# A change to a kernel

A Trainium2 kernel in Tile. Each change is traced through the code before it is run; then its result is given, and at the end why.

## The reference

~~~python
import numpy as np
import jax
import jax.numpy as jnp
def _softmax(x, axis=-1):
    return jax.nn.softmax(x, axis=axis)
def _gelu(x):
    return jax.nn.gelu(x, approximate=True)
def _silu(x):
    return jax.nn.silu(x)
def _sigmoid(x):
    return jax.nn.sigmoid(x)
def _layernorm(x, axis=-1, eps=1e-05):
    m = jnp.mean(x, axis=axis, keepdims=True)
    v = jnp.var(x, axis=axis, keepdims=True)
    return (x - m) / jnp.sqrt(v + eps)
def _scatter_add(tgt, idx, src, axis=0):
    return tgt.at[idx].add(src)
def _segment_sum(src, seg, n):
    return jax.ops.segment_sum(src, seg, n)
kernel_name = 'mk_macaron_d1_jaxref_r4_c5503c'
def setup_inputs(seed: int=0):
    np.random.seed(seed)
    _w = jnp.asarray
    def _L0_attn_setup():
        import jax, jax.numpy as jnp
        import numpy as np
        from jax import lax
        BLOCK_LEN = 128
        NEG_INF = -1000000000.0
        key = jax.random.key(seed)
        ks = jax.random.split(key, 8)
        N, L, Dm = (2, 2048, 1024)
        W, H, dh = (256, 16, 64)
        s = lambda fan: 1.0 / np.sqrt(fan)
        return {'inputs': jax.random.normal(ks[0], (N, L, Dm), jnp.float32), 'conv_w': jax.random.normal(ks[1], (3, Dm, 3 * W), jnp.float32) * s(3 * Dm), 'conv_b': jnp.zeros((3 * W,), jnp.float32), 'wq': jax.random.normal(ks[2], (W, H, dh), jnp.float32) * s(W), 'bq': jnp.zeros((H, dh), jnp.float32), 'wk': jax.random.normal(ks[3], (W, H, dh), jnp.float32) * s(W), 'bk': jnp.zeros((H, dh), jnp.float32), 'wv': jax.random.normal(ks[4], (W, H, dh), jnp.float32) * s(W), 'bv': jnp.zeros((H, dh), jnp.float32), 'wo': jax.random.normal(ks[5], (H, dh, W), jnp.float32) * s(H * dh), 'bo': jnp.zeros((W,), jnp.float32), 'proj_w': jax.random.normal(ks[6], (W, Dm), jnp.float32) * s(W), 'proj_b': jnp.zeros((Dm,), jnp.float32)}
    _L0_attn_in = _L0_attn_setup()
    def _L0_ffn_setup():
        import jax, jax.numpy as jnp
        import numpy as np
        @jax.custom_vjp
        def ste_sign(w):
            return jnp.sign(w)
        def _ste_fwd(w):
            return (jnp.sign(w), w)
        def _ste_bwd(w, g):
            mask = ((w > -1) & (w < 1)).astype(g.dtype)
            return (g * mask,)
        ste_sign.defvjp(_ste_fwd, _ste_bwd)
        key = jax.random.key(seed)
        k = jax.random.split(key, 6)
        B, S, H, O, E = (4, 512, 1024, 1024, 8)
        return {'x': jax.random.normal(k[0], (B, S, H), dtype=jnp.float32), 'weight': jax.random.normal(k[1], (O, H), dtype=jnp.float32) * 0.02, 'bias': jax.random.normal(k[2], (O,), dtype=jnp.float32) * 0.02, 'gate_w': jax.random.normal(k[3], (E, H), dtype=jnp.float32) * 0.02, 'in_channel_scale': jax.random.normal(k[4], (E, H), dtype=jnp.float32), 'out_channel_scale': jax.random.normal(k[5], (E, O), dtype=jnp.float32)}
    _L0_ffn_in = _L0_ffn_setup()
    _d = {'L0_attn_inputs': _L0_attn_in['inputs'], 'L0_attn_conv_w': _L0_attn_in['conv_w'], 'L0_attn_conv_b': _L0_attn_in['conv_b'], 'L0_attn_wq': _L0_attn_in['wq'], 'L0_attn_bq': _L0_attn_in['bq'], 'L0_attn_wk': _L0_attn_in['wk'], 'L0_attn_bk': _L0_attn_in['bk'], 'L0_attn_wv': _L0_attn_in['wv'], 'L0_attn_bv': _L0_attn_in['bv'], 'L0_attn_wo': _L0_attn_in['wo'], 'L0_attn_bo': _L0_attn_in['bo'], 'L0_attn_proj_w': _L0_attn_in['proj_w'], 'L0_attn_proj_b': _L0_attn_in['proj_b'], 'L0_ffn_weight': _L0_ffn_in['weight'], 'L0_ffn_bias': _L0_ffn_in['bias'], 'L0_ffn_gate_w': _L0_ffn_in['gate_w'], 'L0_ffn_in_channel_scale': _L0_ffn_in['in_channel_scale'], 'L0_ffn_out_channel_scale': _L0_ffn_in['out_channel_scale']}
    _x0 = _d['L0_attn_inputs']
    _d['L0_attn_inputs'] = jax.random.normal(jax.random.fold_in(jax.random.key(seed), 1), (1, 2048, 1024), dtype=_x0.dtype)
    del _x0
    return _d
def reference(L0_attn_inputs, L0_attn_conv_w, L0_attn_conv_b, L0_attn_wq, L0_attn_bq, L0_attn_wk, L0_attn_bk, L0_attn_wv, L0_attn_bv, L0_attn_wo, L0_attn_bo, L0_attn_proj_w, L0_attn_proj_b, L0_ffn_weight, L0_ffn_bias, L0_ffn_gate_w, L0_ffn_in_channel_scale, L0_ffn_out_channel_scale):
    def _L0_attn_ref(inputs, conv_w, conv_b, wq, bq, wk, bk, wv, bv, wo, bo, proj_w, proj_b):
        import jax, jax.numpy as jnp
        import numpy as np
        from jax import lax
        BLOCK_LEN = 128
        NEG_INF = -1000000000.0
        N, L, Dm = inputs.shape
        x = lax.conv_general_dilated(inputs, conv_w, window_strides=(1,), padding='SAME', dimension_numbers=('NWC', 'WIO', 'NWC')) + conv_b
        q, k, v = jnp.split(x, 3, axis=-1)
        W_ = q.shape[-1]
        nb = L // BLOCK_LEN
        q = q.reshape(N * nb, BLOCK_LEN, W_)
        k = k.reshape(N * nb, BLOCK_LEN, W_)
        v = v.reshape(N * nb, BLOCK_LEN, W_)
        dh = wq.shape[-1]
        qh = jnp.einsum('btd,dhe->bthe', q, wq) + bq
        kh = jnp.einsum('btd,dhe->bthe', k, wk) + bk
        vh = jnp.einsum('btd,dhe->bthe', v, wv) + bv
        scale = 1.0 / jnp.sqrt(jnp.asarray(dh, qh.dtype))
        scores = jnp.einsum('bqhe,bkhe->bhqk', qh * scale, kh)
        causal = jnp.tril(jnp.ones((BLOCK_LEN, BLOCK_LEN), bool))
        scores = jnp.where(causal, scores, NEG_INF)
        p = jax.nn.softmax(scores, axis=-1)
        o = jnp.einsum('bhqk,bkhe->bqhe', p, vh)
        o = jnp.einsum('bqhe,hed->bqd', o, wo) + bo
        o = o.reshape(N, L, W_)
        return o @ proj_w + proj_b
    def _L0_ffn_ref(x, weight, bias, gate_w, in_channel_scale, out_channel_scale):
        import jax, jax.numpy as jnp
        import numpy as np
        @jax.custom_vjp
        def ste_sign(w):
            return jnp.sign(w)
        def _ste_fwd(w):
            return (jnp.sign(w), w)
        def _ste_bwd(w, g):
            mask = ((w > -1) & (w < 1)).astype(g.dtype)
            return (g * mask,)
        ste_sign.defvjp(_ste_fwd, _ste_bwd)
        B, S, H = x.shape
        xf = x.reshape(-1, H)
        router_logits = xf @ gate_w.T
        routing = jax.nn.softmax(router_logits.astype(jnp.float32), axis=1).astype(x.dtype)
        in_scale = routing @ in_channel_scale
        out_scale = routing @ out_channel_scale
        wb = ste_sign(weight)
        out = xf * in_scale @ wb.T * out_scale + bias
        return out.reshape(B, S, -1)
    x = L0_attn_inputs
    x = x + 0.5 * _L0_ffn_ref(_layernorm(x, axis=-1), L0_ffn_weight, L0_ffn_bias, L0_ffn_gate_w, L0_ffn_in_channel_scale, L0_ffn_out_channel_scale)
    x = x + _L0_attn_ref(_layernorm(x, axis=-1), L0_attn_conv_w, L0_attn_conv_b, L0_attn_wq, L0_attn_bq, L0_attn_wk, L0_attn_bk, L0_attn_wv, L0_attn_bv, L0_attn_wo, L0_attn_bo, L0_attn_proj_w, L0_attn_proj_b)
    x = x + 0.5 * _L0_ffn_ref(_layernorm(x, axis=-1), L0_ffn_weight, L0_ffn_bias, L0_ffn_gate_w, L0_ffn_in_channel_scale, L0_ffn_out_channel_scale)
    return x
_drawn_inputs = setup_inputs
def setup_inputs(seed=0):
    import zlib
    import numpy as np
    out = dict(_drawn_inputs(seed))
    spreads = {'L0_attn_conv_b': (0.0, 0.1),
     'L0_attn_bq': (0.0, 0.8),
     'L0_attn_bk': (0.0, 0.8),
     'L0_attn_bv': (0.0, 0.1),
     'L0_attn_bo': (0.0, 0.1),
     'L0_attn_proj_b': (0.0, 0.1)}
    factors = {'L0_ffn_bias': 8.0}
    for name, (base, spread) in spreads.items():
        noise = np.random.default_rng([zlib.crc32(name.encode()), seed]).standard_normal(out[name].shape)
        drawn = base * np.exp(spread * noise) if base else spread * noise
        out[name] = jnp.asarray(drawn.astype(out[name].dtype))
    for name, factor in factors.items():
        out[name] = (out[name] * factor).astype(out[name].dtype)
    return out
~~~

## The kernel

This version passes the check below.

~~~python
from contextlib import ExitStack
import concourse.bass as bass
import concourse.tile as tile
from concourse import mybir
from concourse.bass import ds, ts
from concourse.masks import make_identity
from concourse._compat import with_exitstack
F32 = mybir.dt.float32
F32R = mybir.dt.float32r
DRAM = bass.MemoryType.DRAM
AF = mybir.ActivationFunctionType
ALU = mybir.AluOpType
AX = mybir.AxisListType
PSUM = bass.MemoryType.PSUM
P = 128
NB = 512
EPS = 1e-5
NEG_INF = -1.0e9
@with_exitstack
def kernel_body(
    ctx: ExitStack,
    tc: tile.TileContext,
    x: bass.AP,
    conv_w: bass.AP,
    conv_b: bass.AP,
    wq: bass.AP,
    bq: bass.AP,
    wk: bass.AP,
    bk: bass.AP,
    wv: bass.AP,
    bv: bass.AP,
    wo: bass.AP,
    bo: bass.AP,
    proj_w: bass.AP,
    proj_b: bass.AP,
    weight_t: bass.AP,
    bias: bass.AP,
    gate_t: bass.AP,
    ics: bass.AP,
    ocs: bass.AP,
    out: bass.AP,
):
    nc = tc.nc
    T, D = x.shape
    E = ics.shape[0]
    W, HE = wq.shape
    DH = 64
    NT = T // P
    DC = D // P
    NW = conv_w.shape[0]
    WC = W // P
    NHP = HE // P
    NG = T // NB
    BPG = NB // P
    NH2 = D // NB
    QC = 32
    QSCALE = 1.0 / (DH**0.5)
    def pool(stack, name, bufs, **kw):
        return stack.enter_context(tc.tile_pool(name=name, bufs=bufs, reuse_waits="tile", **kw))
    const = pool(ctx, "const", 1)
    spill = pool(ctx, "spill", 1, space=DRAM)
    small = pool(ctx, "small", 4)
    banks = {n: pool(ctx, f"ps_{n}", 2, space=PSUM) for n in ("mm", "acc", "tr", "sm")}
    def bank(kind, shape, name):
        return banks[kind].tile(shape, F32, name=name, tag=kind)
    fw = pool(ctx, "fw", 1)
    sw = fw.tile([P, DC, D], F32R, name="sw")
    tables = fw.tile([8 * E, D], F32R, name="tables")
    hbias = fw.tile([P, D], F32, name="hbias")
    b1 = ctx.enter_context(ExitStack())
    cwp = pool(b1, "cwp", 6)
    up = pool(b1, "up", 1)
    vp05 = pool(b1, "vp05", 1)
    tf = b1.enter_context(ExitStack())
    xlp = pool(tf, "xlp", 1, side="right")
    vsp = pool(tf, "vsp", 1, side="right")
    ring = b1.enter_context(ExitStack())
    xring = pool(ring, "xring", 6, side="right")
    xwp = pool(ring, "xwp", 3, side="right")
    xnp = pool(ring, "xnp", 2, side="right")
    x1 = {}
    def load_x(t):
        x1[t] = xring.tile([P, D], F32, name=f"x1_{t}", tag="x1")
        nc.sync.dma_start(out=x1[t], in_=x[ts(t, P), :])
    raws = []
    for n in range(DC):
        if n in (0, 2, 6):
            load_x(len(x1))
        raw = cwp.tile([P, D], F32, name=f"raw_{n}", tag="cw")
        nc.sync.dma_start(out=raw, in_=weight_t[ts(n, P), :])
        raws.append(raw)
    load_x(len(x1))
    def pin(ins):
        tc.keep_in_program_order(ins)
    ident = const.tile([P, P], F32, name="ident")
    make_identity(nc, ident)
    nhalf = const.tile([P, 1], F32, name="nhalf")
    nc.gpsimd.memset(nhalf, -0.5)
    gate_sb = const.tile([P, DC, QC], F32, name="gate_sb")
    nc.gpsimd.memset(gate_sb, 0.0)
    nc.scalar.dma_start(out=gate_sb[:, :, 0:E], in_=gate_t.rearrange("(c p) e -> p c e", p=P))
    fold = const.tile([P, E], F32, name="fold")
    lower = const.tile([8 * E, 1], F32, name="lower")
    sides = const.tile([8 * E, 1], F32, name="sides")
    def small_constants():
        nc.vector.tensor_copy(fold, ident[:, 0:E])
        for j in range(1, 4):
            nc.vector.tensor_tensor(fold, fold, ident[:, ds(j * QC, E)], ALU.add)
        half = ident[0 : 8 * E, 0 : 8 * E].rearrange("p (g h j) -> p g h j", g=2, h=2)[:, :, 1, :]
        nc.vector.tensor_reduce(lower, half, AX.XY, ALU.add)
        nc.vector.tensor_scalar(sides, lower, -2.0, 1.0, ALU.mult, ALU.add)
    def table_loads(tmp):
        raw = tmp.tile([8 * E, 2, D], F32, name="tables_raw", tag="y")[:, 0, :]
        for n, src in enumerate((ics, ocs)):
            nc.gpsimd.dma_start(
                out=raw[ts(n, 4 * E), :], in_=src.unsqueeze(0).broadcast_to([4, E, D])
            )
        return raw
    def table_terms(tmp, raw):
        upper = tmp.tile([8 * E, 2, D], F32R, name="tables_upper", tag="y")[:, 0, :]
        nc.scalar.copy(upper, raw)
        pin(nc.vector.tensor_scalar(raw, raw, lower, None, ALU.mult))
        nc.vector.scalar_tensor_tensor(tables, upper.bitcast(F32), sides, raw, ALU.mult, ALU.add)
    conv_b_sb = const.tile([P, NW], F32, name="conv_b_sb")
    bq_sb = const.tile([P, NHP], F32, name="bq_sb")
    bk_sb = const.tile([P, NHP], F32, name="bk_sb")
    bv_sb = const.tile([P, NHP], F32, name="bv_sb")
    bo_sb = const.tile([P, WC], F32, name="bo_sb")
    def normalize(dst, src, name, pinned=False):
        stats = small.tile([P, NH2, 6], F32, name=f"st_{name}", tag="stats")
        for h in range(NH2):
            ins = nc.vector.bn_stats(out=stats[:, h, :], in_=src[:, ts(h, NB)])
            if pinned:
                pin(ins)
        mv = small.tile([P, 2], F32, name=f"mv_{name}", tag="mv")
        nc.vector.bn_aggr(out=mv, in_=stats)
        rstd = small.tile([P, 1], F32, name=f"rs_{name}", tag="rstd")
        nc.vector.tensor_scalar(rstd, mv[:, 1:2], EPS, None, ALU.add)
        nc.gpsimd.tensor_tensor(rstd, rstd, nhalf, ALU.pow)
        shift = small.tile([P, 1], F32, name=f"sh_{name}", tag="shift")
        nc.gpsimd.tensor_scalar(shift, mv[:, 0:1], rstd, -1.0, ALU.mult, ALU.mult)
        nc.scalar.activation(dst, src, AF.Identity, bias=shift, scale=rstd)
    class Ffn:
        def __init__(self, name, work, xnp, first, end, row, ahead, after, beside):
            self.name, self.work, self.xnp, self.first, self.end = name, work, xnp, first, end
            self.row, self.ahead, self.after, self.beside = row, ahead, after, beside
            self.xns, self.xnTs, self.lgps, self.routs, self.rTs, self.oscs, self.ys = ({} for _ in range(7))
        def norm(self, t):
            self.ahead(t)
            xt = self.row(t)
            xn = self.xnp.tile([P, D], F32, name=f"xn_{self.name}_{t}", tag="xn")
            normalize(xn, xt, f"{self.name}_{t}", self.first < t < self.first + 5)
            nc.gpsimd.tensor_tensor(xt, xt, hbias, ALU.add)
            self.xns[t] = xn
        def transpose(self, t):
            xn = self.xns.pop(t)
            xnT = self.work.tile([P, DC, P], F32, name=f"xnT_{self.name}_{t}", tag="xnT", bufs=3)
            for h in range(DC // 4):
                tr = bank("tr", [P, 4, P], f"tr_{self.name}_{t}_{h}")
                for c in range(4):
                    nc.tensor.transpose(tr[:, c, :], xn[:, ts(4 * h + c, P)], ident)
                nc.scalar.copy(xnT[:, 4 * h : 4 * h + 4, :], tr)
            self.xnTs[t] = xnT
        def gate(self, t):
            xnT = self.xnTs[t]
            lgp = bank("sm", [P, P], f"lgp_{self.name}_{t}")
            for c in range(DC):
                nc.tensor.matmul(
                    lgp[ts(c % 4, QC), :],
                    lhsT=gate_sb[:, c, :],
                    rhs=xnT[:, c, :],
                    start=(c < 4),
                    stop=(c >= DC - 4),
                )
            lgs = small.tile([P, P], F32, name=f"lgs_{self.name}_{t}", tag="lgs", bufs=2)
            nc.scalar.copy(lgs, lgp)
            self.lgps[t] = lgs
        def route(self, t):
            lg = bank("sm", [P, E], f"lg_{self.name}_{t}")
            nc.tensor.matmul(lg, lhsT=self.lgps.pop(t), rhs=fold, start=True, stop=True)
            nmax = small.tile([P, 1], F32, name=f"nm_{self.name}_{t}", tag="nmax")
            nc.vector.tensor_reduce(nmax, lg, AX.X, ALU.max, negate=True)
            rout = small.tile([P, E], F32, name=f"ro_{self.name}_{t}", tag="rout")
            rsum = small.tile([P, 1], F32, name=f"rsum_{self.name}_{t}", tag="rsum")
            nc.scalar.activation(rout, lg, AF.Exp, bias=nmax, accum_out=rsum)
            nc.vector.reciprocal(rsum, rsum)
            rhl = small.tile([P, 4, 2, E], F32R, name=f"rhl_{self.name}_{t}", tag="rhl")
            copies = rout.unsqueeze(1).broadcast_to([P, 4, E])
            nc.vector.tensor_scalar(rhl[:, :, 0, :], copies, rsum, None, ALU.mult)
            nc.vector.scalar_tensor_tensor(
                rhl[:, :, 1, :], copies, rsum, rhl[:, :, 0, :].bitcast(F32), ALU.mult, ALU.subtract
            )
            self.routs[t] = rhl
        def turn(self, t):
            rt = bank("sm", [8 * E, P], f"rt_{self.name}_{t}")
            nc.tensor.transpose(rt, self.routs.pop(t).bitcast(F32).rearrange("p a b e -> p (a b e)"), ident)
            rT = small.tile([8 * E, P], F32R, name=f"rT_{self.name}_{t}", tag="rT", bufs=2)
            nc.vector.tensor_copy(rT, rt)
            self.rTs[t] = rT
        def scale(self, t):
            xnT, rT = self.xnTs.pop(t), self.rTs[t]
            yhl = self.work.tile([P, 2, DC, P], F32R, name=f"y_{self.name}_{t}", tag="y")
            for h in range(DC // 4):
                sc = bank("tr", [P, 4, P], f"is_{self.name}_{t}_{h}")
                for c in range(4):
                    nc.tensor.matmul(
                        sc[:, c, :],
                        lhsT=tables[0 : 4 * E, ts(4 * h + c, P)],
                        rhs=rT[0 : 4 * E, :],
                        start=True,
                        stop=True,
                    )
                y = xnT[:, 4 * h : 4 * h + 4, :]
                nc.vector.tensor_tensor(y, y, sc, ALU.mult)
                yh, yl = (yhl[:, n, 4 * h : 4 * h + 4, :] for n in range(2))
                nc.scalar.copy(yh, y)
                nc.gpsimd.tensor_tensor(yl, y, yh.bitcast(F32), ALU.subtract)
            self.ys[t] = yhl
        def out_scale(self, t):
            rT = self.rTs.pop(t)
            osc = self.work.tile([P, D], F32, name=f"os_{self.name}_{t}", tag="osc")
            for h in range(NH2):
                po = bank("acc", [P, NB], f"po_{self.name}_{t}_{h}")
                nc.tensor.matmul(
                    po,
                    lhsT=rT[4 * E : 8 * E, :],
                    rhs=tables[4 * E : 8 * E, ts(h, NB)],
                    start=True,
                    stop=True,
                )
                nc.scalar.mul(osc[:, ts(h, NB)], po, 0.5)
            self.oscs[t] = osc
        def main(self, t, h):
            y, osc, xrow = self.ys[t], self.oscs[t], self.row(t)
            pm = bank("mm", [P, NB], f"pm_{self.name}_{t}_{h}")
            for c in range(DC):
                for n in range(2):
                    nc.tensor.matmul(
                        pm,
                        lhsT=y[:, n, c, :],
                        rhs=sw[:, c, ts(h, NB)],
                        start=(c == 0 and n == 0),
                        stop=(c == DC - 1 and n == 1),
                    )
            o, xt = osc[:, ts(h, NB)], xrow[:, ts(h, NB)]
            nc.vector.tensor_tensor(o, pm, o, ALU.mult)
            nc.vector.tensor_tensor(xt, xt, o, ALU.add)
            if h == NH2 - 1:
                del self.ys[t], self.oscs[t]
        def fill(self):
            a, b = self.first, min(self.first + 2, self.end)
            return [
                lambda: [self.norm(n) for n in range(a, b)],
                lambda: self.transpose(a),
                lambda: self.gate(a),
                lambda: (self.route(a), self.on(self.transpose, a + 1)),
                lambda: (self.turn(a), self.on(self.gate, a + 1)),
                lambda: (self.scale(a), self.out_scale(a)),
                lambda: (self.on(self.route, a + 1), self.on(self.norm, a + 2)),
            ]
        def on(self, stage, t, *more):
            if self.first <= t < self.end:
                stage(t, *more)
        def run(self):
            for t in range(self.first, self.end):
                self.on(self.norm, t + 3)
                self.on(self.turn, t + 1)
                self.on(self.transpose, t + 2)
                self.on(self.scale, t + 1)
                self.on(self.main, t, 0)
                self.on(self.gate, t + 2)
                self.on(self.out_scale, t + 1)
                self.on(self.after, t - 1)
                self.on(self.main, t, 1)
                self.on(self.route, t + 2)
                self.beside(t)
    NK = 6
    SCALES = (1.0 / 4, -1.0 / 6, -1.0 / 6, 1.0 / 24, 1.0 / 24, 1.0)
    HALVES = 2
    TH = T // HALVES
    NQ = TH // 4
    QT = P // 4
    TPH = NT // HALVES
    ROW = QT + 1
    LEFT, RIGHT = 3 * ROW - 1, QT
    win_dram = [spill.tile([P, DC, 4 * ROW], F32, name=f"win_{t}") for t in range(NT)]
    v_dram = [spill.tile([P, NK, TPH, DC * QT], F32, name=f"v_{half}") for half in range(HALVES)]
    x2, xws, xls, V = {}, {}, {}, {}
    def next_x(t):
        if t not in x1:
            load_x(t)
    def window(t):
        if t not in xws:
            xws[t] = xwp.tile([P, DC, 4 * ROW], F32, name=f"xw_{t}", tag="xw")
            nc.gpsimd.memset(xws[t][:, :, 2 * ROW - 1 :: 2 * ROW], 0.0)
            if t == 0:
                nc.gpsimd.memset(xws[t][:, :, LEFT : LEFT + 1], 0.0)
            if t == NT - 1:
                nc.gpsimd.memset(xws[t][:, :, RIGHT : RIGHT + 1], 0.0)
        return xws[t]
    def norm_transpose(t):
        xn = xnp.tile([P, D], F32, name=f"x2n_{t}", tag="xn")
        x2[t] = spill.tile([P, D], F32, name=f"x2_{t}")
        nc.sync.dma_start(out=x2[t], in_=x1[t])
        normalize(xn, x1.pop(t), f"x2_{t}")
        xw = window(t)
        for h in range(DC // 4):
            tr = bank("tr", [P, 4, P], f"tr2_{t}_{h}")
            for c in range(4):
                nc.tensor.transpose(tr[:, c, :], xn[:, ts(4 * h + c, P)], ident)
            rows4 = xw[:, 4 * h : 4 * h + 4, :].rearrange("p c (k q) -> p c k q", q=ROW)
            nc.scalar.copy(rows4[:, :, :, 0:QT], tr.rearrange("p c (q k) -> p c k q", k=4))
        if t > 0:
            nc.gpsimd.tensor_copy(xws[t - 1][:, :, RIGHT : RIGHT + 1], xw[:, :, 0:1])
            nc.sync.dma_start(out=win_dram[t - 1], in_=xws.pop(t - 1))
        if t + 1 < NT:
            nc.gpsimd.tensor_copy(window(t + 1)[:, :, LEFT : LEFT + 1], xw[:, :, LEFT + QT : LEFT + ROW])
        else:
            nc.sync.dma_start(out=win_dram[t], in_=xws.pop(t))
    def load_window(t):
        xls[t] = xlp.tile([P, DC, 4 * ROW], F32, name=f"xl_{t}", tag="xl")
        nc.sync.dma_start(out=xls[t], in_=win_dram[t])
    def transform(n):
        t, second = divmod(n, 2)
        if not second:
            load_window(t)
            vs = vsp.tile([P, NK, DC, QT], F32, name=f"vs_{t}", tag="vs")
            xls[t] = xls[t], vs
        xl, vs = xls[t]
        d = [xl[:, :, ds(at, QT)] for at in (LEFT, 0, ROW, 2 * ROW, LEFT + 1, 1)]
        v = [vs[:, k, :, :] for k in range(NK)]
        tmp = vsp.tile([P, DC, QT], F32, name=f"vt_{n}", tag="vt")
        if not second:
            nc.vector.scalar_tensor_tensor(v[1], d[2], -4.0, d[4], ALU.mult, ALU.add)
            nc.vector.scalar_tensor_tensor(tmp, d[1], -4.0, d[3], ALU.mult, ALU.add)
            nc.vector.tensor_tensor(v[2], v[1], tmp, ALU.subtract)
            nc.vector.tensor_tensor(v[1], v[1], tmp, ALU.add)
            nc.vector.tensor_tensor(v[3], d[4], d[2], ALU.subtract)
            nc.vector.tensor_tensor(v[0], d[0], d[2], ALU.subtract)
        else:
            nc.vector.scalar_tensor_tensor(v[0], v[0], 4.0, v[3], ALU.mult, ALU.add)
            nc.vector.tensor_tensor(tmp, d[3], d[1], ALU.subtract)
            nc.vector.scalar_tensor_tensor(v[4], tmp, -2.0, v[3], ALU.mult, ALU.add)
            nc.vector.scalar_tensor_tensor(v[3], tmp, 2.0, v[3], ALU.mult, ALU.add)
            nc.vector.tensor_tensor(v[5], d[5], d[3], ALU.subtract)
            nc.vector.scalar_tensor_tensor(v[5], tmp, -4.0, v[5], ALU.mult, ALU.add)
            nc.sync.dma_start(
                out=v_dram[t // TPH][:, :, t % TPH, :], in_=vs.rearrange("p k c q -> p k (c q)")
            )
    def beside(t):
        for n in range(2 * TPH):
            if t == 3 + n * 12 // (2 * TPH):
                transform(n)
        if t == NT - 3:
            load_g(0, 0)
            load_g(0, 1)
        if t == NT - 2:
            load_v(0, vp05, (0, 5))
    def load_v(half, vp, ks):
        for k in ks:
            V[half, k] = vp.tile([P, TPH, DC, QT], F32, name=f"v_{half}_{k}", tag=f"v{k}")
            nc.sync.dma_start(out=V[half, k].rearrange("p t c q -> p t (c q)"), in_=v_dram[half][:, k])
    gs, us = {}, {}
    def load_g(half, w):
        for j in range(3):
            gs[half, w, j] = cwp.tile([P, DC, P], F32, name=f"g_{half}_{w}_{j}", tag="cw")
            nc.sync.dma_start(out=gs[half, w, j], in_=conv_w[w, :, j])
    qkv_dram = [[spill.tile([P, TH], F32, name=f"qkv_{half}_{w}") for w in range(NW)] for half in range(HALVES)]
    def taps(half, w, ks):
        g = [gs[half, w, j] for j in range(3)]
        u = us.setdefault((half, w), {})
        for k in ks:
            u[k] = up.tile([P, DC, P], F32, name=f"u_{half}_{w}_{k}", tag=f"u{k}")
        su = up.tile([P, DC, P], F32, name=f"su_{half}_{w}_{ks[0]}", tag="su")
        if ks[0] == 1:
            pin(nc.vector.tensor_tensor(su, g[0], g[2], ALU.add))
            nc.vector.tensor_tensor(u[1], su, g[1], ALU.add)
            nc.vector.tensor_tensor(u[2], su, g[1], ALU.subtract)
        else:
            nc.vector.scalar_tensor_tensor(su, g[2], 4.0, g[0], ALU.mult, ALU.add)
            nc.vector.scalar_tensor_tensor(u[3], g[1], 2.0, su, ALU.mult, ALU.add)
            nc.vector.scalar_tensor_tensor(u[4], g[1], -2.0, su, ALU.mult, ALU.add)
    PAIRS = ((0, 5), (1, 2), (3, 4))
    def conv(half, mp):
        order = [(w, i) for w in range(NW) for i in range(len(PAIRS))]
        if half == 0:
            order.insert(1, order.pop(len(PAIRS)))
        ms = {}
        for at, (w, i) in enumerate(order):
            m = ms.setdefault(w, {})
            acc = bank("mm" if at % 2 == 0 else "acc", [P, 2, NQ], f"cv_{half}_{w}_{i}")
            for n, k in enumerate(PAIRS[i]):
                uk = gs[half, w, 0 if k == 0 else 2] if i == 0 else us[half, w][k]
                for c in range(DC):
                    nc.tensor.matmul(
                        acc[:, n, :].rearrange("p (t q) -> p t q", q=QT),
                        lhsT=uk[:, c, :],
                        rhs=V[half, k][:, :, c, :],
                        start=(c == 0),
                        stop=(c == DC - 1),
                    )
            for n, k in enumerate(PAIRS[i]):
                m[k] = mp.tile([P, NQ], F32, name=f"m_{half}_{w}_{k}", tag=f"m{k}", bufs=2 if i == 0 else 1)
                if k == 1:
                    nc.scalar.activation(
                        m[k], acc[:, n, :], AF.Identity, bias=conv_b_sb[:, w : w + 1], scale=SCALES[k]
                    )
                else:
                    nc.scalar.mul(m[k], acc[:, n, :], SCALES[k])
            if i == len(PAIRS) - 1:
                if half + 1 < HALVES or w + 2 < NW:
                    load_g(half + (w + 2) // NW, (w + 2) % NW)
                ahead = divmod(half * NW + w + 1, NW)
                if ahead[0] < HALVES:
                    taps(*ahead, (1, 2))
                y = mp.tile([P, NQ, 4], F32, name=f"y4_{half}_{w}", tag="y4")
                pp, rr = (mp.tile([P, NQ], F32, name=f"c_{half}_{w}_{n}", tag=f"c{n}", bufs=1) for n in range(2))
                qq, ss = m[2], m[4]
                nc.vector.tensor_tensor(pp, m[1], m[2], ALU.add)
                nc.vector.tensor_tensor(qq, m[1], m[2], ALU.subtract)
                nc.vector.tensor_tensor(rr, m[3], m[4], ALU.add)
                nc.vector.tensor_tensor(ss, m[3], m[4], ALU.subtract)
                nc.vector.tensor_tensor(m[0], m[0], pp, ALU.add)
                nc.vector.tensor_tensor(y[:, :, 0], m[0], rr, ALU.add)
                nc.vector.scalar_tensor_tensor(y[:, :, 1], ss, 2.0, qq, ALU.mult, ALU.add)
                nc.vector.scalar_tensor_tensor(y[:, :, 2], rr, 4.0, pp, ALU.mult, ALU.add)
                nc.vector.tensor_tensor(m[5], m[5], qq, ALU.add)
                nc.vector.scalar_tensor_tensor(y[:, :, 3], ss, 8.0, m[5], ALU.mult, ALU.add)
                nc.sync.dma_start(out=qkv_dram[half][w], in_=y.rearrange("p q j -> p (q j)"))
                if ahead[0] < HALVES:
                    taps(*ahead, (3, 4))
            if half == 0 and at < 2 * TPH:
                transform(2 * TPH + at)
    def sign(*chunks):
        for c in chunks:
            pin(nc.scalar.activation(sw[:, c, :], raws[c], AF.Sign))
    with ExitStack() as ph:
        work = pool(ph, "work1", 2, side="right")
        ffn = Ffn("f1", work, xnp, 0, NT, lambda t: x1[t], next_x, norm_transpose, beside)
        raw = table_loads(ffn.work)
        nc.gpsimd.dma_start(out=hbias, in_=bias.broadcast_to([P, D]))
        parts = ffn.fill()
        small_constants()
        nc.gpsimd.tensor_scalar(hbias, hbias, 0.5, None, ALU.mult)
        parts[0]()
        sign(0, 1)
        for part, chunks in zip(parts[1:], ((2,), (3,), (4,), (5,), (6, 7), ())):
            part()
            if part is parts[1]:
                table_terms(ffn.work, raw)
            sign(*chunks)
        for dst, src in ((conv_b_sb, conv_b), (bq_sb, bq), (bk_sb, bk), (bv_sb, bv), (bo_sb, bo)):
            tc.keep_in_program_order(nc.gpsimd.dma_start(out=dst, in_=src))
        ffn.run()
    vp14 = pool(b1, "vp14", 1)
    load_v(0, vp14, (1, 2, 3, 4))
    taps(0, 0, (1, 2))
    norm_transpose(NT - 1)
    taps(0, 0, (3, 4))
    ring.close()
    mp = pool(b1, "mp", 2)
    conv(0, mp)
    tf.close()
    load_v(1, vp05, (0, 5))
    load_v(1, vp14, (1, 2, 3, 4))
    b2 = ctx.enter_context(ExitStack())
    aw = pool(b2, "aw", 1, side="right")
    qkvp = pool(b2, "qkvp", 2, side="right")
    qkvs = {}
    def load_qkv(g):
        qkvs[g] = qkvp.tile([P, NW, NB], F32, name=f"qkv_{g}", tag="qkv")
        half, at = divmod(g * NB, TH)
        for w in range(NW):
            nc.sync.dma_start(out=qkvs[g][:, w, :], in_=qkv_dram[half][w][:, ds(at, NB)])
    def load_rows(pl, w_dram, name, n):
        w_sb = pl.tile([P, w_dram.shape[0] // P, n], F32, name=name)
        pin(nc.sync.dma_start(out=w_sb, in_=w_dram.rearrange("(c p) n -> p c n", p=P)))
        return w_sb
    load_qkv(0)
    wv_sb, wq_sb, wk_sb = (load_rows(aw, a, n, HE) for a, n in ((wv, "wv_sb"), (wq, "wq_sb"), (wk, "wk_sb")))
    conv(1, mp)
    b1.close()
    b3 = ctx.enter_context(ExitStack())
    f2 = ctx.enter_context(ExitStack())
    rring = pool(b3, "rring", 8)
    rows, x3 = {}, {}
    def load_rows2(t):
        rows[t] = rring.tile([P, D], F32, name=f"xf_{t}", tag="x")
        nc.sync.dma_start(out=rows[t], in_=x3[t])
    def store(t):
        nc.sync.dma_start(out=out[ts(t, P), :], in_=rows.pop(t))
    with ExitStack() as ph:
        ow = pool(ph, "ow", 1)
        ap2 = pool(ph, "ap2", 2)
        ap4 = pool(ph, "ap4", 4)
        load_qkv(1)
        wo_sb, pw_sb = load_rows(ow, wo, "wo_sb", W), load_rows(ow, proj_w, "pw_sb", D)
        projb_sb = ow.tile([P, D], F32, name="projb_sb")
        nc.sync.dma_start(out=projb_sb, in_=proj_b.broadcast_to([P, D]))
        PPV = NB // P
        steps = [(g, hp) for g in range(NG) for hp in range(NHP)]
        vhs, qks, prs, pTs, oTs, accs = {}, {}, {}, {}, {}, {}
        def stage_qkv(g, hp):
            if hp == 0 and g > 0 and g + 1 < NG:
                load_qkv(g + 1)
            if hp == 1:
                for t in range(g * BPG, (g + 1) * BPG):
                    rows[t] = rring.tile([P, D], F32, name=f"xr_{t}", tag="x")
                    nc.sync.dma_start(out=rows[t], in_=x2[t])
            if 3 <= hp < 3 + BPG:
                xt = rows[g * BPG + hp - 3]
                pin(nc.gpsimd.tensor_tensor(xt, xt, projb_sb, ALU.add))
            if hp % PPV == 0:
                half = hp // PPV
                vh = ap2.tile([P, BPG, NB], F32, name=f"vh_{g}_{half}", tag="vh")
                for b in range(BPG):
                    pv = bank("mm", [P, NB], f"pv_{g}_{half}_{b}")
                    for c in range(WC):
                        nc.tensor.matmul(
                            pv,
                            lhsT=qkvs[g][:, 2 * WC + c, ts(b, P)],
                            rhs=wv_sb[:, c, ts(half, NB)],
                            start=(c == 0),
                            stop=(c == WC - 1),
                        )
                    if b % 2 == 0:
                        nc.scalar.copy(vh[:, b, :], pv)
                    else:
                        nc.vector.tensor_copy(vh[:, b, :], pv)
                vhs[g, half] = vh
            got = []
            for n, (w_sb, first) in enumerate(((wq_sb, 0), (wk_sb, WC))):
                pq = bank("mm", [P, NB], f"pq_{g}_{hp}_{n}")
                for c in range(WC):
                    nc.tensor.matmul(
                        pq,
                        lhsT=w_sb[:, c, ts(hp, P)],
                        rhs=qkvs[g][:, first + c, :],
                        start=(c == 0),
                        stop=(c == WC - 1),
                    )
                h = ap2.tile([P, NB], F32, name=f"qk_{g}_{hp}_{n}", tag=f"qk{n}")
                if n == 0:
                    nc.vector.tensor_scalar(h, pq, bq_sb[:, hp : hp + 1], QSCALE, ALU.add, ALU.mult)
                else:
                    nc.vector.tensor_scalar(h, pq, bk_sb[:, hp : hp + 1], None, ALU.add)
                got.append(h)
            qks[g, hp] = got
        def stage_softmax(g, hp):
            qh, kh = qks.pop((g, hp))
            sc = [bank("tr", [P, BPG, P], f"sc_{g}_{hp}_{j}") for j in range(2)]
            for b in range(BPG):
                for j in range(2):
                    nc.tensor.matmul(
                        sc[j][:, b, :],
                        lhsT=qh[ts(j, DH), ts(b, P)],
                        rhs=kh[ts(j, DH), ts(b, P)],
                        start=True,
                        stop=True,
                    )
            prs[g, hp] = []
            for j in range(2):
                p = ap4.tile([P, BPG, P], F32, name=f"p_{g}_{hp}_{j}", tag="p")
                nc.scalar.copy(p, sc[j])
                nc.gpsimd.affine_select(
                    out=p,
                    in_=p,
                    pattern=[[0, BPG], [-1, P]],
                    compare_op=ALU.is_ge,
                    fill=NEG_INF,
                    base=0,
                    channel_multiplier=1,
                )
                nmax = small.tile([P, BPG], F32, name=f"anm_{g}_{hp}_{j}", tag="anmax")
                nc.vector.tensor_reduce(nmax, p, AX.X, ALU.max, negate=True)
                asum = small.tile([P, BPG], F32, name=f"asum_{g}_{hp}_{j}", tag="asum")
                for b in range(BPG):
                    nc.scalar.activation(
                        p[:, b, :],
                        p[:, b, :],
                        AF.Exp,
                        bias=nmax[:, b : b + 1],
                        accum_out=asum[:, b : b + 1],
                    )
                nc.vector.reciprocal(asum, asum)
                nc.vector.tensor_tensor(p, p, asum.unsqueeze(2).broadcast_to([P, BPG, P]), ALU.mult)
                prs[g, hp].append(p)
        def stage_transpose(g, hp):
            pTs[g, hp] = []
            for j, p in enumerate(prs.pop((g, hp))):
                pt = bank("sm", [P, BPG, P], f"pt_{g}_{hp}_{j}")
                for b in range(BPG):
                    nc.tensor.transpose(pt[:, b, :], p[:, b, :], ident)
                pT = ap4.tile([P, BPG, P], F32, name=f"pT_{g}_{hp}_{j}", tag="pT")
                if j == 0:
                    nc.scalar.copy(pT, pt)
                else:
                    nc.vector.tensor_copy(pT, pt)
                pTs[g, hp].append(pT)
        def stage_values(g, hp):
            pT, vh = pTs.pop((g, hp)), vhs[g, hp // PPV]
            po = bank("sm", [P, BPG, P], f"ao_{g}_{hp}")
            for b in range(BPG):
                for j in range(2):
                    nc.tensor.matmul(
                        po[ts(j, DH), b, :],
                        lhsT=vh[:, b, ds((hp % PPV) * P + j * DH, DH)],
                        rhs=pT[j][:, b, :],
                        start=True,
                        stop=True,
                    )
            oT = ap2.tile([P, BPG, P], F32, name=f"oT_{g}_{hp}", tag="oT")
            nc.vector.tensor_scalar(oT, po, bv_sb[:, hp : hp + 1], None, ALU.add)
            oTs[g, hp] = oT
        def stage_wo(g, hp):
            oT = oTs.pop((g, hp)).rearrange("p b q -> p (b q)")
            if hp == 0:
                accs[g] = [bank("acc", [P, NB], f"acc_{g}_{m}") for m in range(WC)]
            for m in range(WC):
                nc.tensor.matmul(
                    accs[g][m],
                    lhsT=wo_sb[:, hp, ts(m, P)],
                    rhs=oT,
                    start=(hp == 0),
                    stop=(hp == NHP - 1),
                )
            if hp == NHP - 1:
                o2T = ap2.tile([P, WC, NB], F32, name=f"o2T_{g}", tag="o2T", bufs=1)
                for m in range(WC):
                    nc.scalar.activation(o2T[:, m, :], accs[g][m], AF.Identity, bias=bo_sb[:, m : m + 1])
                accs[g] = o2T
        def stage_proj(g):
            o2T = accs.pop(g)
            for b in range(BPG):
                for h in range(NH2):
                    pp = bank("mm", [P, NB], f"pp_{g}_{b}_{h}")
                    for m in range(WC):
                        nc.tensor.matmul(
                            pp,
                            lhsT=o2T[:, m, ts(b, P)],
                            rhs=pw_sb[:, m, ts(h, NB)],
                            start=(m == 0),
                            stop=(m == WC - 1),
                        )
                    xt = rows[g * BPG + b][:, ts(h, NB)]
                    nc.vector.tensor_tensor(xt, pp, xt, ALU.add)
                t = g * BPG + b
                x3[t] = spill.tile([P, D], F32, name=f"x3_{t}")
                nc.sync.dma_start(out=x3[t], in_=rows.pop(t))
        stages = (stage_qkv, stage_softmax, stage_transpose, stage_values, stage_wo)
        ended, parts = None, []
        for i in range(len(steps) + len(stages)):
            for n, stage in enumerate(stages):
                if 0 <= i - n < len(steps):
                    stage(*steps[i - n])
                if n == 0 and i == len(steps) - 1:
                    b2.close()
                    work = pool(f2, "work2", 2, side="right")
                    ffn = Ffn("f2", work, work, 0, NT, lambda t: rows[t], load_rows2, store, lambda t: None)
                    parts = ffn.fill()
                if n == 1 and ended is not None:
                    stage_proj(ended)
                    ended = None
                if n in (1, 3) and i >= len(steps) and parts:
                    parts.pop(0)()
            last = i - (len(stages) - 1)
            if 0 <= last < len(steps) and steps[last][1] == NHP - 1:
                ended = steps[last][0]
    for part in parts:
        part()
    ffn.run()
    store(NT - 1)
    f2.close()
    b3.close()
def kernel(**inputs):
    import numpy as _np
    import concourse.bacc as _bacc
    import concourse.tile as _tile
    from concourse import mybir as _mybir
    from concourse.bass_utils import run_bass_kernel_spmd as _run
    i = {
        n.replace("L0_attn_", "").replace("L0_ffn_", ""): _np.asarray(v) for n, v in inputs.items()
    }
    def columns(b):
        return b.reshape(-1, P).T
    d, w3 = i["conv_w"].shape[1:]
    w = i["wq"].shape[0]
    laid = {
        "x": i["inputs"].reshape(-1, d),
        "conv_w": i["conv_w"].reshape(3, d // P, P, w3 // P, P).transpose(3, 2, 0, 1, 4),
        "conv_b": columns(i["conv_b"]),
        "wq": i["wq"].reshape(w, -1),
        "bq": columns(i["bq"]),
        "wk": i["wk"].reshape(w, -1),
        "bk": columns(i["bk"]),
        "wv": i["wv"].reshape(w, -1),
        "bv": columns(i["bv"]),
        "wo": i["wo"].reshape(-1, w),
        "bo": columns(i["bo"]),
        "proj_w": i["proj_w"],
        "proj_b": i["proj_b"].reshape(1, d),
        "weight_t": i["weight"].T,
        "bias": i["bias"].reshape(1, d),
        "gate_t": i["gate_w"].T,
        "ics": i["in_channel_scale"],
        "ocs": i["out_channel_scale"],
    }
    nc = _bacc.Bacc("TRN2", target_bir_lowering=False, num_devices=1)
    arrays, args = {}, []
    for name, a in laid.items():
        a = _np.ascontiguousarray(a)
        arrays[f"in_{name}_dram"] = a
        args.append(
            nc.dram_tensor(f"in_{name}_dram", a.shape, _mybir.dt.from_np(a.dtype), kind="ExternalInput").ap()
        )
    args.append(nc.dram_tensor("out_0_dram", laid["x"].shape, _mybir.dt.float32, kind="ExternalOutput").ap())
    with _tile.TileContext(nc) as tc:
        kernel_body(tc, *args)
    r = _run(nc, [arrays], core_ids=[0])
    return r.results[0]["out_0_dram"].reshape(i["inputs"].shape)
~~~

## The check

Each version is built for the chip and then run in the instruction-level simulator with its race detector on. The run must end, and the outputs must be finite and agree with the reference within bounds. A version can fail by a data race, a semaphore race, a deadlock, NaN or inf, wrong values, a read of memory that it has not written, or a refusal by the build. The simulator fills memory that was never written with NaN and refuses most reads of bytes that still belong to an earlier tile. Tile gives a tile its slot at its first write; tiles of one tag take their slots in the order in which the code first writes them, while other ready work may be reordered; a deadlock over slots is found when the kernel is built.

## Change 1, to the kernel above

~~~diff
--- before.py
+++ after.py
@@ -429,8 +429,8 @@
                 nc.sync.dma_start(out=qkv_dram[half][w], in_=y.rearrange("p q j -> p (q j)"))
                 if ahead[0] < HALVES:
                     taps(*ahead, (3, 4))
-            if half == 0 and at < 2 * TPH:
-                transform(2 * TPH + at)
+            if half == 0 and at % 2 == 0 and at // 2 < 2 * TPH:
+                transform(2 * TPH + at // 2)
     def sign(*chunks):
         for c in chunks:
             pin(nc.scalar.activation(sw[:, c, :], raws[c], AF.Sign))
~~~

### Trace

1. The diff has one hunk, at the end of the loop in `conv(half, mp)`.
   - The guard `at < 2 * TPH` becomes `at % 2 == 0 and at // 2 < 2 * TPH`.
   - The argument `2 * TPH + at` becomes `2 * TPH + at // 2`.
   - It touches the calls of `transform`, and through them tags "xl", "vs" and "vt", the reads of `win_dram`, and the writes of `v_dram[1]`. No PSUM bank, shape or operand changes.

2. Constants. T = 2048, P = 128, so NT = 16. HALVES = 2, so TPH = 8 and 2 * TPH = 16. `conv_w` is laid out by `.transpose(3, 2, 0, 1, 4)` with 768 / 128 = 6 as its first dimension, so NW = 6. `order` has 6 * 3 = 18 entries. The insert and pop in half 0 only reorder them. So `at` runs 0..17.

3. The guard by hand in half 0, before the change. at = 0 gives `transform(16)`, at = 7 gives 23, at = 15 gives 31, and at = 16 and 17 do nothing. That is 16 calls, two for each of tiles 8..15, since `t, second = divmod(n, 2)`.

4. The same after the change. at = 0 gives `transform(16)`, at = 1 nothing, at = 2 gives 17, at = 8 gives 20, at = 14 gives 23, at = 16 gives 24, and at = 17 nothing. The largest `at // 2` reached is 8, so `at // 2 < 16` never limits anything. The calls are n = 16..24, nine in number. Seven are missing: n = 25..31.

5. Is something else making the missing calls? The other caller is `beside(t)`, with `for n in range(2 * TPH)`, so n = 0..15 at `t == 3 + n * 12 // 16`: t = 3 for n = 0 and t = 14 for n = 15. That covers tiles 0..7 only. In half 1, `conv(1, mp)` fails `half == 0`. No other printed line calls `transform`.

6. Writes of `v_dram[1]`. The only writer is in the `else` branch: `out=v_dram[t // TPH][:, :, t % TPH, :]`, reached when `second` is 1, so n odd. The odd n made are 17, 19, 21 and 23, for tiles 8..11, which fill slots 0..3. n = 24 is the first part of tile 12 and stores nothing. Slots 4..7 are never written, for all 6 values of k and all 256 columns of each.

7. Does anything read slots 4..7? After `tf.close()` come `load_v(1, vp05, (0, 5))` and `load_v(1, vp14, (1, 2, 3, 4))`. Each copies `in_=v_dram[half][:, k]`, the whole [128, 8, 256] plane. Half of it has no writer. `v_dram` tiles have distinct names in `spill`, which has one buffer and stays open for the body, and no earlier data is shown to lie there. The simulator's fill of unwritten memory is NaN, so the load of V[1, k][:, 4:8] reads NaN.

8. Onward path. `conv(1, mp)` uses `rhs=V[half, k][:, :, c, :]`, viewed by the output as t = 8, q = 32. Columns 128..255 of each 256-column accumulation would take NaN from t = 4..7. They would pass through `m[k]` and `y` into `qkv_dram[1][w]`, then `qkvs[2]` and `qkvs[3]`. Columns 512..1023 of that half are groups g = 3 entirely, so rows 1536..2047 of attention would be NaN. `stage_proj` would add them to the rows, and the output would be affected.

9. Could the unfinished tile 12 stall or refuse earlier? `transform(24)` loads xl_12 through the one "xl" slot, after transform(23) last read xl_11. It writes v[0..3] of vs_12 in the one "vs" slot after the tile 11 store reads that slot. v[4] and v[5] stay unwritten and nothing reads them. vt_24 takes the one "vt" slot normally. `tf.close()` needs only these accessors to finish. Writes of `win_dram[13..15]` are simply unread. No cycle arises.

10. Races. `load_v(1, ...)` reuses the V slots after half 0's matmuls as before, and the same tiles carry the dependencies on `v_dram[1]`. The lines show a missing producer rather than an unordered one. Spacing the calls out also keeps n ascending, so tile 11's first part precedes its second.

11. Weighing. The certain fault on every schedule is that slots 4..7 of `v_dram[1]` are loaded without a writer. It is a read of unwritten DRAM, which in this simulator is a read of NaN fill. No explicit stale-tile refusal applies, since no earlier tile owns those bytes. The forecast is that non-finite values surface, at the load or at the first matmuls of `conv(1, mp)`, before any output comparison. The neighbouring possibility is that the unwritten read itself is what gets reported.

Verdict before the run: it produces NaN or inf (chance of passing: 2 in 100).

### Result

The version produced NaN or inf.

~~~text
NonfiniteError: v_1_164 has 131072 nan elements, 50%
~~~

## Trying a fix

Steps 4, 6 and 7 found it: slots 4..7 of `v_dram[1]` have no writer. The message's 131072 is half of 128 * 8 * 256, one plane that `load_v` reads from `v_1`. Visiting only even `at` must still make all sixteen calls, two per visit.

~~~diff
--- before.py
+++ after.py
@@ -430,6 +430,7 @@
                 if ahead[0] < HALVES:
                     taps(*ahead, (3, 4))
-            if half == 0 and at % 2 == 0 and at // 2 < 2 * TPH:
-                transform(2 * TPH + at // 2)
+            if half == 0 and at % 2 == 0 and at < 2 * TPH:
+                transform(2 * TPH + at)
+                transform(2 * TPH + at + 1)
     def sign(*chunks):
         for c in chunks:
~~~

Even `at` from 0 to 14 now gives n = 16..31, both parts of tiles 8..15, so all eight slots of `v_dram[1]` are stored before half 1 loads them. The new risk is the single "vt" slot taken twice in one step; both users are vector instructions in order. "xl" and "vs" keep their tile order. No space is added, so a pass is expected. Chance of passing: 95 in 100.

The patched version passed the check.

The run confirms that with sixteen calls made the check passes; the patched version was not run on a chip. The patch cures the fault: every slot of `v_dram[1]` gets its store. It keeps the visits to even `at`, but gives up the even spacing of single calls, since both parts of a tile now come together. Another place would be a loop after `conv(0, mp)`, before `tf.close()`, making the seven calls left over.

## Why change 1 failed

A buffer loaded whole needs every slot covered by a store before the load, and here the stores ride on another loop's trips. Before the change, one call on each of the first 16 of 18 trips protected these lines.

A chip would be harmed too (not run): `conv(1, mp)` would use whatever DRAM held for those tiles, and output rows 1536 to 2047 could not be relied on.

The trace in hindsight. Steps 4 to 6 decided it.

Step 8 has one false detail, "then `qkvs[2]` and `qkvs[3]`": `load_qkv` takes `divmod(g * NB, TH)`, so g = 2 reads columns 0 to 511 of half 1, which come from tiles 8 to 11 and are clean. Only `qkvs[3]` would take the NaN, as the same step's rows 1536 to 2047 imply.

Step 11 left open whether it would surface "at the load or at the first matmuls". The name and the half plane in the message likely point to the load of `v_dram[1]`, reported as NaN and not as a separate unwritten-read refusal. The patched version's pass showed no second fault.

To carry over. When a change thins out or delays calls that a loop makes beside other work, count the calls up to the loop's last trip and match the stores they make with every slot the later whole-buffer load reads.
